# Rework of the block loop: low-rank factors loaded in two batches into idle SBUF, a second stacked-operand buffer, transposes woven into the base matmuls, and the routing steps respread

A Trainium2 kernel in raw Bass, reviewed for correctness before it was run.

## The reference

~~~python
import numpy as np
import jax
import jax.numpy as jnp
def _softmax(x, axis=-1):
    return jax.nn.softmax(x, axis=axis)
def _gelu(x):
    return jax.nn.gelu(x, approximate=True)
def _silu(x):
    return jax.nn.silu(x)
def _sigmoid(x):
    return jax.nn.sigmoid(x)
def _layernorm(x, axis=-1, eps=1e-05):
    m = jnp.mean(x, axis=axis, keepdims=True)
    v = jnp.var(x, axis=axis, keepdims=True)
    return (x - m) / jnp.sqrt(v + eps)
def _scatter_add(tgt, idx, src, axis=0):
    return tgt.at[idx].add(src)
def _segment_sum(src, seg, n):
    return jax.ops.segment_sum(src, seg, n)
kernel_name = 'mk_cond_resid_d2_seqx_r2_c85c95'
def setup_inputs(seed: int=0):
    np.random.seed(seed)
    _w = jnp.asarray
    def _rec_inputs():
        import jax
        import jax.numpy as jnp
        _rk = jax.random.key(seed)
        x = -0.0002928 + 1 * jax.random.normal(jax.random.fold_in(_rk, 1), (8, 512, 512), jnp.float32)
        _lenS = 512 - jax.random.randint(jax.random.fold_in(_rk, 7), (8,), 0, max(1, 512 // 4) + 1, jnp.int32)
        _lenS2 = 512 - jax.random.randint(jax.random.fold_in(_rk, 8), (8,), 0, max(1, 512 // 4) + 1, jnp.int32)
        cond_1024 = -0.00356592 + 0.997978 * jax.random.normal(jax.random.fold_in(_rk, 11), (8, 512), jnp.float32)
        return (x, cond_1024)
    x, cond_1024 = _rec_inputs()
    def _L0_cond_setup():
        import jax, jax.numpy as jnp
        import numpy as np
        B, T, D = (128, 32, 512)
        ADA, INTER, RANK = (512, 512, 8)
        LN_EPS = 1e-05
        def _layernorm(x, g, b):
            mu = jnp.mean(x, axis=-1, keepdims=True)
            var = jnp.var(x, axis=-1, keepdims=True)
            return (x - mu) * jax.lax.rsqrt(var + LN_EPS) * g + b
        key = jax.random.key(seed)
        ks = jax.random.split(key, 9)
        return {'x': jax.random.normal(ks[0], (B, T, D), dtype=jnp.float32), 'ada_emb': jax.random.normal(ks[1], (B, ADA), dtype=jnp.float32), 'base_layer': jax.random.normal(ks[2], (D, D), dtype=jnp.float32), 'w1': jax.random.normal(ks[3], (ADA, INTER), dtype=jnp.float32) * 0.02, 'b1': jnp.zeros((INTER,), dtype=jnp.float32), 'w2': jax.random.normal(ks[4], (INTER, 2 * D * RANK), dtype=jnp.float32) * 0.02, 'b2': jnp.zeros((2 * D * RANK,), dtype=jnp.float32), 'ln_g': jnp.ones((ADA,), dtype=jnp.float32), 'ln_b': jnp.zeros((ADA,), dtype=jnp.float32)}
    _L0_cond_all = _L0_cond_setup()
    _L0_cond_in = {k: v for k, v in _L0_cond_all.items() if k in ('base_layer', 'w1', 'b1', 'w2', 'b2', 'ln_g', 'ln_b')}
    del _L0_cond_all
    def _L1_cond_setup():
        import jax, jax.numpy as jnp
        import numpy as np
        D, HS, HE, E, K = (512, 1024, 512, 8, 2)
        B, T = (4, 512)
        N_SHARED = 1
        key = jax.random.key(seed)
        ks = jax.random.split(key, 9)
        g = lambda k, shape, s: jax.random.normal(k, shape, jnp.float32) * s
        return {'x': g(ks[0], (B, T, D), 1.0), 't_emb': g(ks[1], (B, D), 1.0), 'router_W': g(ks[2], (2 * D, E), 0.01), 'router_bias': jnp.zeros((E,), jnp.float32), 'w1': g(ks[3], (D, HS), 0.02), 'w3': g(ks[4], (D, HS), 0.02), 'w2': g(ks[5], (HS, D), 0.02), 'W1e': g(ks[6], (E, D, HE), 0.02), 'W2e': g(ks[7], (E, HE, D), 0.02)}
    _L1_cond_all = _L1_cond_setup()
    _L1_cond_in = {k: v for k, v in _L1_cond_all.items() if k in ('router_W', 'router_bias', 'w1', 'w3', 'w2', 'W1e', 'W2e')}
    del _L1_cond_all
    return {'x': x, 'cond_1024': cond_1024, 'L0_cond_base_layer': _L0_cond_in['base_layer'], 'L0_cond_w1': _L0_cond_in['w1'], 'L0_cond_b1': _L0_cond_in['b1'], 'L0_cond_w2': _L0_cond_in['w2'], 'L0_cond_b2': _L0_cond_in['b2'], 'L0_cond_ln_g': _L0_cond_in['ln_g'], 'L0_cond_ln_b': _L0_cond_in['ln_b'], 'L1_cond_router_W': _L1_cond_in['router_W'], 'L1_cond_router_bias': _L1_cond_in['router_bias'], 'L1_cond_w1': _L1_cond_in['w1'], 'L1_cond_w3': _L1_cond_in['w3'], 'L1_cond_w2': _L1_cond_in['w2'], 'L1_cond_W1e': _L1_cond_in['W1e'], 'L1_cond_W2e': _L1_cond_in['W2e']}
def reference(x, cond_1024, L0_cond_base_layer, L0_cond_w1, L0_cond_b1, L0_cond_w2, L0_cond_b2, L0_cond_ln_g, L0_cond_ln_b, L1_cond_router_W, L1_cond_router_bias, L1_cond_w1, L1_cond_w3, L1_cond_w2, L1_cond_W1e, L1_cond_W2e):
    import jax
    import jax.numpy as jnp
    def _L0_cond_ref(x, ada_emb, base_layer, w1, b1, w2, b2, ln_g, ln_b):
        import jax, jax.numpy as jnp
        import numpy as np
        B, T, D = (128, 32, 512)
        ADA, INTER, RANK = (512, 512, 8)
        LN_EPS = 1e-05
        def _layernorm(x, g, b):
            mu = jnp.mean(x, axis=-1, keepdims=True)
            var = jnp.var(x, axis=-1, keepdims=True)
            return (x - mu) * jax.lax.rsqrt(var + LN_EPS) * g + b
        b, t, d = x.shape
        ae = _layernorm(ada_emb, ln_g, ln_b)
        h = jax.nn.gelu(ae @ w1 + b1, approximate=False)
        xw = h @ w2 + b2
        x_a, x_b = jnp.split(xw, 2, axis=-1)
        x_a = x_a.reshape(b, d, RANK)
        x_b = x_b.reshape(b, d, RANK)
        layer = base_layer[None, :, :] + jnp.einsum('bdr,bkr->bdk', x_a, x_b)
        out = jnp.einsum('btc,bco->bto', x, layer)
        return x + out
    def _L1_cond_ref(x, t_emb, router_W, router_bias, w1, w3, w2, W1e, W2e):
        import jax, jax.numpy as jnp
        import numpy as np
        D, HS, HE, E, K = (512, 1024, 512, 8, 2)
        B, T = (4, 512)
        N_SHARED = 1
        Bb, Tt, C = x.shape
        xf = x.reshape(-1, C)
        tf = jnp.broadcast_to(t_emb[:, None, :], (Bb, Tt, C)).reshape(-1, C)
        N = xf.shape[0]
        shared = jax.nn.silu(xf @ w1) * (xf @ w3) @ w2
        s = jax.nn.sigmoid((jnp.concatenate([xf, tf], axis=-1) @ router_W).astype(jnp.float32))
        sel_scores = s + router_bias
        _, topk_idx = jax.lax.top_k(sel_scores, K)
        s_sel = jnp.take_along_axis(s, topk_idx, axis=1)
        denom = s_sel.sum(axis=1, keepdims=True)
        gates = jnp.where(denom > 1e-09, s_sel / (denom + 1e-09), 1.0 / K).astype(x.dtype)
        combine = jnp.zeros((N, E), x.dtype).at[jnp.arange(N)[:, None], topk_idx].add(gates)
        h = jax.nn.gelu(jnp.einsum('nc,ech->enh', xf, W1e), approximate=False)
        y = jnp.einsum('enh,ehc->enc', h, W2e)
        routed = jnp.einsum('ne,enc->nc', combine, y)
        return ((shared + routed) / (N_SHARED + K)).reshape(Bb, Tt, C)
    x = x + _L0_cond_ref(x, cond_1024, L0_cond_base_layer, L0_cond_w1, L0_cond_b1, L0_cond_w2, L0_cond_b2, L0_cond_ln_g, L0_cond_ln_b)
    x = x + _L1_cond_ref(x, cond_1024, L1_cond_router_W, L1_cond_router_bias, L1_cond_w1, L1_cond_w3, L1_cond_w2, L1_cond_W1e, L1_cond_W2e)
    return x
_drawn_inputs = setup_inputs
def setup_inputs(seed=0):
    import zlib
    import numpy as np
    out = dict(_drawn_inputs(seed))
    spreads = {'L0_cond_b1': (0.0, 0.398),
     'L0_cond_b2': (0.0, 0.1),
     'L0_cond_ln_g': (1.0, 0.6),
     'L0_cond_ln_b': (0.0, 0.8),
     'L1_cond_router_bias': (0.0, 1.126)}
    factors = {'L1_cond_router_W': 2.698}
    for name, (base, spread) in spreads.items():
        noise = np.random.default_rng([zlib.crc32(name.encode()), seed]).standard_normal(out[name].shape)
        drawn = base * np.exp(spread * noise) if base else spread * noise
        out[name] = jnp.asarray(drawn.astype(out[name].dtype))
    for name, factor in factors.items():
        out[name] = (out[name] * factor).astype(out[name].dtype)
    return out
~~~

## The kernel before

This version passed the check below.

Parts that the change does not touch are left out, as marked.

~~~python
from contextlib import ExitStack
import concourse.bass as bass
from concourse import mybir
ALU = mybir.AluOpType
ACT = mybir.ActivationFunctionType
F32 = mybir.dt.float32
F32R = mybir.dt.float32r
I32 = mybir.dt.int32
U32 = mybir.dt.uint32
AX = mybir.AxisListType.X
ds = bass.ds
P = 128
TOPK = 2
LN_EPS = 1e-5
GATE_EPS = 1e-9
CH = 512
ROW, EROW, LAST = range(3)
COLS = 3
def build(nc, x, cond, base, cw1, cb1, cw2, cb2, ln_g, ln_b, rw, rb, w1, w3, w2, w1e, w2e, out):
    NB, T, D = x.shape
    KC = D // P
    TT = T // P
    HS = w1.shape[1]
    HC = HS // P
    E, _, HE = w1e.shape
    RK = cw2.shape[1] // (2 * D)
    N = NB * T
    NT = N // P
    GR = TT * P
    REGION = N + GR
    QC = 256
    PIECE = KC * QC
    PIECES = (2 * KC * HS + HC * D) // PIECE
    GROUPS_MAX = (N * TOPK + E * (GR - 1)) // GR
    SURE = N * TOPK // GR
    TAB = -(-(GROUPS_MAX + 1) // 8) * 8
    assert NB == 8 and T == D == HE == CH and TT == KC == 4 and E == 8 and HS == 1024 and RK == 8
    EARLY = 2
    CC = P * RK
    LOADS = cw2.shape[1] // CC
    RING = 3
    LOW, SCORES, STACK = 32, 64, 96
    KS = 72
    GB = 2
    GT = GB * TT
    NG = NB // GB
    NF = NB - 2
    HELD, KEPT = 0, 1
    F0 = 2
    xwh_d = nc.dram_tensor("xwh_d", (P, D), F32R, kind="Internal").ap()
    xwl_d = nc.dram_tensor("xwl_d", (P, D), F32R, kind="Internal").ap()
    x1_d = nc.dram_tensor("x1_d", (N, D), F32, kind="Internal").ap()
    xs_d = nc.dram_tensor("xs_d", (E * REGION, D), F32, kind="Internal").ap()
    tab_d = nc.dram_tensor("tab_d", (TAB, COLS), I32, kind="Internal").ap()
    ys_d = nc.dram_tensor("ys_d", (GROUPS_MAX * GR, D), F32, kind="Internal").ap()
    x_view = x.rearrange("b (t p) d -> p (b t) d", p=P)
    x1_view = x1_d.rearrange("(n p) d -> p n d", p=P)
    out_view = out.rearrange("b (t p) d -> p (b t) d", p=P)
    w1e_view = w1e.rearrange("e (k p) n -> p (e k) n", p=P)
    w2e_view = w2e.rearrange("e (k p) n -> p (e k) n", p=P)
    cw2_view = cw2.rearrange("(k p) n -> p k n", p=P)
    cb2_view = cb2.rearrange("(a k p r) -> p a k r", a=2, k=KC, p=P)
    xwh_rows = xwh_d.rearrange("(r a b) n -> a b r n", a=2, b=NB)
    xwl_rows = xwl_d.rearrange("(r a b) n -> a b r n", a=2, b=NB)
    def row_bc(v, parts):
        return v.rearrange("(a n) -> a n", a=1).broadcast_to([parts, v.shape[0]])
    with ExitStack() as ctx:
        def sb(name, shape, dt=F32, where=ctx):
            return where.enter_context(nc.sbuf_tensor(name, shape, dt))
        def sem(name):
            return ctx.enter_context(nc.semaphore(name))
        M = [ctx.enter_context(nc.psum_tensor(f"M{i}", [P, CH], F32)) for i in range(4)]
        K = [ctx.enter_context(nc.psum_tensor(f"K{i}", [P, CH], F32)) for i in range(2)]
        L = ctx.enter_context(nc.psum_tensor("L", [P, CH], F32))
        Rb = ctx.enter_context(nc.psum_tensor("Rb", [P, CH], F32))
        U = K
        V = [L, Rb]
        G = K + V
# ... lines 79 to 81 left out
        CP = M[2:4]
        WP, TP, SP_, XWP = M[2], M[3], L, Rb
        with ExitStack() as st:
# ... lines 85 to 93 left out
            Gm = sb("Gm", [P, NB, E], F32, st)
            XTB = sb("XTB", [P, KC, RK, 2, NB], F32, st)
        with ExitStack() as st:
            sb("up_hold", [P, 3, KC, HS], F32, st)
            x1tok3 = sb("x1tok3", [P, TT, D], F32, st)
            x1tok4 = sb("x1tok4", [P, TT, D], F32, st)
        xtok_b = w2c[:, 0, 2:4, :].rearrange("p k (u d) -> p (k u) d", u=2)
        w13h = sb("w13h", [P, 2, HS // QC, KC, QC], F32R)
        w13l = sb("w13l", [P, 2, HS // QC, KC, QC], F32R)
        with ExitStack() as st:
            bh = sb("bh", [P, KC, D], F32R, st)
            bl = sb("bl", [P, KC, D], F32R, st)
            xtok = sb("xtok", [P, TT, D], F32, st)
# ... lines 107 to 150 left out
        with ExitStack() as st:
            SA = sb("SA", [P, KC, NB, STACK], F32R, st)
            SB = sb("SB", [KS, 2, D], F32R, st)
        x1h = sb("x1h", [P, KC, T], F32R)
        x1l = sb("x1l", [P, KC, T], F32R)
        with ExitStack() as st:
            with ExitStack() as z:
                XW = sb("XW", [P, D], F32, z)
# ... lines 159 to 193 left out
                wraw.append(sb("wraw1", [P, PIECE], F32, z))
            xT.append((sb("xTh2", [P, KC, T], F32R, st), sb("xTl2", [P, KC, T], F32R, st)))
            with ExitStack() as z:
                basep = sb("basep", [P, KC, D], F32, z)
            x1tok7 = sb("x1tok7", [P, TT, D], F32, st)
        heldh, heldl = xT[0]
        x1tok = [x1tok0, x1tok1, x1tok2, x1tok3, x1tok4, x1tok5, x1tok6, x1tok7]
        with ExitStack() as st:
            xr = sb("xr", [P, TT, 4, P], F32, st)
            e1raw = sb("e1raw", [P, KC, HE], F32, st)
            xt = sb("xt", [P, 2, KC, P], F32, st)
            e1h = sb("e1h", [P, KC, HE], F32R, st)
            e1l = sb("e1l", [P, KC, HE], F32R, st)
# ... lines 207 to 302 left out
        S, F = Ffn("s"), Ffn("f")
# ... lines 304 to 330 left out
        gate_f = sem("gate_f")
        acc = sem("acc")
        comb = sem("comb")
        out_st = sem("out_st")
        block = ctx.enter_context(nc.Block())
        D_VAR, D_AE, D_AET, D_HPRE, D_HT, D_TBS, D_TB = 3, 8, 9, 10, 14, 16, 17
        X_AFTER = {1: 0, 2: 1, 4: 2, 5: 3}
        X_LATE = {1: 0, 2: 1, 4: 2, 6: 3}
        LATE = range(EARLY + 1, NB - 1)
        def turned_at(b):
            return X_LATE if b in LATE else X_AFTER
        def closed_at(b):
            return {3: 0, 4: 1, 6: 2, 7: 3} if b in LATE else {2 * t + 1: t for t in range(TT)}
        def x_home(b):
            if b >= 3 and b % 2 == 1:
                return xtok_b, xb_in, (b - 3) // 2
            return xtok, x_in, b if b < 3 else b // 2 + 1
        K_USES = [("x", 0, 0), ("x", 0, 1), ("x", 0, 3)] + [("x", b, t) for b in range(1, NB) for t in range(TT)]
        K_AT = {u: n for n, u in enumerate(K_USES)}
        def k_bank(kind, b, t):
            if (kind, b, t) == ("x", 0, 2):
                return Rb
            return K[K_AT[kind, b, t] % 2]
        def k_free(eng, kind, b, t):
            n = K_AT[kind, b, t] - 2
            if n >= 0:
                was, wb, wt = K_USES[n]
                eng.wait_ge(xt_lo, wb * TT + wt + 1)
        def s_bank(b):
            return Rb if b == 1 else L
        def kept(eng, n):
            eng.wait_ge(*((base_sb, n + 1) if n < EARLY * TT else (tok_sb, n - EARLY * TT + 1)))
        def x1_ready(eng, b):
            eng.wait_ge(*((corr_f, b * TT + TT) if b < EARLY else (tok_sb, (b - EARLY) * TT + TT)))
        def corrected(eng, b):
            eng.wait_ge(corr_ps if b < EARLY else main_ps, b * TT + TT)
        def tok_left(eng, b):
            eng.wait_ge(scat[b], 16 * TT * TOPK)
# ... lines 369 to 372 left out
        H_FREE, Y_FREE, YO_FREE = 2, KC, 16
# ... lines 374 to 398 left out
        def ffn_act(act, ffn, b, none, after={}, amid={}):
            for h in range(HC):
# ... lines 401 to 408 left out
                before(act, ffn, b, h, none)
                nc.scalar.copy(gTh[:, h % 2], slf[:, h % 2]).then_inc(ffn.g_hi, 1)
                if h in after:
                    after[h]()
        def ffn_dve(dve, ffn, b, after={}, amid={}):
            for h in range(HC):
# ... lines 415 to 421 left out
                nc.vector.tensor_tensor(gTl[:, h % 2], slf[:, h % 2], gTh[:, h % 2].bitcast(F32),
                                        ALU.subtract).then_inc(ffn.g_lo, 1)
                if h in after:
                    after[h]()
        def load_piece(sp, n):
# ... lines 427 to 432 left out
            else:
                src = w2.rearrange("(k p) n -> p k n", p=P)[:, n // 3 * 2:n // 3 * 2 + 2, :]
                dst = wraw[n % 2][:].rearrange("p (k c) -> p k c", k=2)
            sp.dma_start(dst, src).then_inc(wraw_in[n % 2], 16)
        def ranks(g):
            if g == NG - 1:
                return M[TT - 1][:, 0:(GT + 1) * E]
            at_ = 2 * GT * E + (g % 2) * (GT + 1) * E
            return Rb[:, at_:at_ + (GT + 1) * E]
        RANK_IN = (3, 4, 6)
        PIECE_AT = {(6, 1): 0, (7, 4): 1}
        PIECE_AFTER = {0: (3, 4), 1: (5, 6), 2: (7, 8), 3: (9,), 4: (10,), 5: (11,)}
        @block.sync
        def _(sp):
            for dst, src in ((craw[:], cond), (lng[:], row_bc(ln_g, 8)), (lnb[:], row_bc(ln_b, 8))):
                sp.dma_start(dst, src).then_inc(small_in, 16)
            for t in range(TT):
                sp.dma_start(xtok[:, t], x_view[:, t, :]).then_inc(x_in[t], 16)
                sp.dma_start(basep[:, t], base[t * P:(t + 1) * P, :]).then_inc(base_in[t], 16)
            for dst, src in ((w1c[:], cw1.rearrange("(k p) n -> p k n", p=P)),
                             (rwr[:], rw.rearrange("(k p) e -> p k e", p=P))):
                sp.dma_start(dst, src).then_inc(net_in, 16)
            sp.dma_start(cb1T[:], cb1.rearrange("(k p) -> p k", p=P), allow_slow_non_contiguous=True).then_inc(net_in, 16)
            def load_net(n):
                if n >= RING:
                    sp.wait_ge(cond_ps, n - RING + 1)
                sp.dma_start(w2c[:, n % RING], cw2_view[:, :, n * CC:(n + 1) * CC]).then_inc(w2c_in[n % RING], 16)
            def load_x(b, t):
                home, landed, _ = x_home(b)
                if b == 3:
                    sp.wait_ge(cond_ps, LOADS - 1)
                else:
                    sp.wait_ge(xt_ps, (b - (1 if b < 3 else 2)) * TT + t + 1)
                sp.dma_start(home[:, t], x_view[:, b * TT + t, :]).then_inc(landed[t], 16)
            def store_tok(b):
                x1_ready(sp, b)
# ... lines 469 to 477 left out
            for dst, src in ((b2v[:, 0], cb2_view[:, 0]),
                             (b2v[:, 1], cb2_view[:, 1]),
                             (rbias[:], row_bc(rb, P))):
                sp.dma_start(dst, src).then_inc(late_in, 16)
            for n in range(2, 6):
                load_net(n)
# ... lines 484 to 632 left out
        def _(pool):
            nc.gpsimd.memset(ident[:], 0.0).then_inc(consts, 1)
            nc.gpsimd.memset(ones[:], 1.0).then_inc(consts, 1)
            pool.wait_ge(consts, 2)
            nc.gpsimd.affine_select(out=ident[:], in_=ident[:], compare_op=ALU.not_equal, fill=1.0, base=0,
                                    pattern=[[-1, P]], channel_multiplier=1).then_inc(consts, 1)
            pool.wait_ge(base_lo, KC)
            nc.gpsimd.affine_select(out=upper[:], in_=ones[:], compare_op=ALU.is_gt, fill=0.0, base=0,
                                    pattern=[[1, P]], channel_multiplier=-1).then_inc(consts, 1)
            nc.gpsimd.iota(iota8[:], pattern=[[1, E]], base=0, channel_multiplier=0,
                           allow_small_or_imprecise_dtypes=True).then_inc(consts, 1)
            nc.gpsimd.iota(iotap[:], pattern=[[1, 1]], base=0, channel_multiplier=1,
                           allow_small_or_imprecise_dtypes=True).then_inc(consts, 1)
            nc.gpsimd.memset(zeros[:], 0.0).then_inc(consts, 1)
            nc.gpsimd.memset(hTz[:], 0.0).then_inc(consts, 1)
            nc.gpsimd.memset(SA[:].bitcast(F32), 0.0).then_inc(consts, 1)
            nc.gpsimd.memset(SB[:].bitcast(F32), 0.0).then_inc(consts, 1)
            nc.gpsimd.memset(XTB[:], 0.0).then_inc(consts, 1)
            nc.gpsimd.memset(stk[:].bitcast(F32), 0.0).then_inc(consts, 1)
            nc.gpsimd.memset(mkE[:], 0.0).then_inc(consts, 1)
            nc.gpsimd.memset(keep[:], 1.0).then_inc(consts, 1)
            pool.wait_ge(consts, 14)
            nc.gpsimd.memset(keep[:, :, 0:1], 0.0).then_inc(consts, 1)
            pool.wait_ge(late_in, 16 * 3)
            for k in range(KC):
                nc.gpsimd.tensor_copy(
                    b2rep[:, k].rearrange("p (r a b) -> p r a b", r=RK, a=2),
                    b2v[:, :, k].rearrange("p a r -> p r a").unsqueeze(3).broadcast_to([P, RK, 2, NB])).then_inc(b2_f, 1)
            def load_factors(b):
                i = b % 2
                if b >= 2:
                    corrected(pool, b - 2)
                alone(pool)
                for rows, src in (((0, RK), xwh_rows), ((RK, 2 * RK), xwh_rows), ((2 * RK, 3 * RK), xwl_rows),
                                  ((LOW, LOW + RK), xwh_rows)):
                    pool.dma_start(SB[rows[0]:rows[1], i], src[1, b]).then_inc(sb_in[i], 16)
            pool.wait_ge(xw_hi, 1)
            alone(pool)
            pool.dma_start(xwh_d, XWh[:]).then_inc(xw_out, 16)
            pool.wait_ge(xw_lo, 1)
            alone(pool)
            pool.dma_start(xwl_d, XWl[:]).then_inc(xw_out, 16)
            pool.wait_ge(consts, 15)
            pool.wait_ge(xw_out, 32)
            for b in range(5):
                load_factors(b)
            for b in range(NB):
                if b in (2, 3, 4):
                    load_factors(b + 3)
                pool.wait_ge(pos_rdy, b // GB + 1)
                x1_ready(pool, b)
                alone(pool)
                for t in range(TT):
                    for k in range(TOPK):
                        c = (b * TT + t) * TOPK + k
                        pool.indirect_dma_start(
                            out=xs_d, out_offset=bass.IndirectOffsetOnAxis(ap=pos_int[:, c:c + 1].bitcast(U32), axis=0),
                            in_=x1tok[b][:, t, :], in_offset=None).then_inc(scat[b], 16)
            pool.wait_ge(tab_in, 16)
            last = value(pool, LAST, 0, GROUPS_MAX - 1, 1)
# ... lines 693 to 698 left out
            def gather(b, m):
                nc.gpsimd.tensor_copy(pos_fix[:], ypos[:, ds(b * (TT * TOPK), TT * TOPK)]).then_inc(pos_f, 1)
                pool.wait_ge(pos_f, m + 1)
                if not (isinstance(m, int) and m == 0):
# ... lines 703 to 715 left out
        def _(act):
            def cut_piece(i):
                act.wait_ge(wraw_in[i % 2], 16 * (i // 2 + 1))
                nc.scalar.copy(piece_of(w13h, w2h, i), wraw[i % 2][:]).then_inc(wsh, 1)
            def xt_hi_(b, t):
                act.wait_ge(xt_ps, b * TT + t + 1)
                if b >= 3 and t == 0:
                    act.wait_ge(s_ps, b - 2)
                    act.wait_ge(main_ps, (b - 3) * TT + TT)
                nc.scalar.copy(xT[b % 3][0][:, :, t * P:(t + 1) * P],
                               k_bank("x", b, t)[:].rearrange("p (c n) -> p c n", c=KC)).then_inc(xt_hi, 1)
            def held_hi_(t):
                act.wait_ge(held_turned, t + 1)
                if t == 0:
                    act.wait_ge(main_ps, (NB - 1) * TT)
                nc.scalar.copy(heldh[:, :, t * P:(t + 1) * P], heldT[:, :, t]).then_inc(held_hi, 1)
            def keep_tok(b, t):
                act.wait_ge(main_ps, b * TT + t + 1)
                if b == 2:
                    act.wait_ge(xw_out, 32)
                nc.scalar.copy(x1tok[b][:, t], base_bank(b, t)[:]).then_inc(base_sb if b < EARLY else tok_sb, 1)
            def st_hi(b):
                act.wait_ge(s_ps, b + 1)
                if b > 0:
                    corrected(act, b - 1)
                nc.scalar.copy(stk[0:LOW + RK], s_bank(b)[0:LOW + RK, :]).then_inc(s_hi, 1)
            def exp_scores(g):
                act.wait_ge(z_sb, g + 1)
                nc.scalar.activation(ex[:], zx[:], ACT.Exp, scale=-1.0).then_inc(ez, 1)
            act.wait_ge(d0, D_VAR)
            nc.scalar.activation(stats[:, 9:10], stats[:, 8:9], ACT.Sqrt).then_inc(a0, 1)
            for k in range(KC):
# ... lines 748 to 757 left out
            act.wait_ge(b2_ps, 1)
            nc.scalar.copy(biasXW[:], TP[:]).then_inc(bias_sb, 1)
            def keep_turned(o):
                act.wait_ge(bt_ps, o + 1)
                nc.scalar.copy(baseT[:, o], (L if o % 2 == 0 else TP)[:]).then_inc(bt_sb, 1)
            for o in range(KC):
                keep_turned(o)
            keep_tok(1, 0)
            act.wait_ge(xw_f, 1)
            nc.scalar.copy(XWh[:].rearrange("p (j c f) -> p c j f", j=4, c=KC),
                           XW[:].rearrange("p (c j f) -> p c j f", j=4, c=KC)).then_inc(xw_hi, 1)
            act.wait_ge(consts, 15)
            act.wait_ge(xtb_sb, 1)
            for at_ in (0, 2 * RK, LOW):
                nc.scalar.copy(SA[:, :, :, at_:at_ + RK],
                               TP[:].rearrange("p (k r a b) -> p a k b r", k=KC, r=RK, a=2)[:, 0]).then_inc(sa_hi, 1)
            keep_tok(1, 1)
            act.wait_ge(weff_ps, 1)
# ... lines 776 to 785 left out
            st_hi(1)
            exp_scores(0)
            for b in range(EARLY, NB):
                if b not in LATE:
                    st_hi(b)
                for h in range(2 * TT):
                    if h in turned_at(b):
                        if b + 1 < NB:
                            xt_hi_(b + 1, turned_at(b)[h])
                        else:
                            held_hi_(X_AFTER[h])
                    if b in LATE and h == 1:
                        st_hi(b)
                    if h in closed_at(b):
                        keep_tok(b, closed_at(b)[h])
                    if h == (4 if b in LATE else 3) and b % 2 == 1:
                        exp_scores(b // 2)
# ... lines 803 to 806 left out
            def cut_kept():
                for c in range(KC):
                    act.wait_ge(kept_turned, TT)
                    if c == 0:
                        act.wait_ge(main_ps, NB * TT)
                    nc.scalar.copy(x1h[:, c], keptT[:, c].rearrange("p t n -> p (t n)")).then_inc(x1_hi, 1)
            def cut_e1(g, m):
                act.wait_ge(e1_in, g * 16 + 16)
                if not first(g):
                    act.wait_ge(h_ps, g * KC - KC + m + 1)
                cols = slice(m * P, (m + 1) * P)
                nc.scalar.copy(e1h[:, :, cols], e1raw[:, :, cols]).then_inc(e1_hi, 1)
            def cut_e2(g, m):
                act.wait_ge(e2_in, g * 16 + 16)
                act.wait_ge(y_ps, g * TT + Y_FREE)
                nc.scalar.copy(e2h[:, m], e2raw[:, m]).then_inc(e2_hi, 1)
            def cut_x(g, t):
                act.wait_ge(xt_f, g * TT + t + 1)
                if first(g):
                    act.wait_ge(S.v_ps, 2 * HC)
                else:
                    act.wait_ge(h_ps, g * KC)
                nc.scalar.copy(x1h[:, :, t * P:(t + 1) * P], xt[:, t % 2]).then_inc(xg_hi, 1)
            def gelu(g, m):
                act.wait_ge(h_ps, g * KC + m + 1)
# ... lines 832 to 834 left out
                act.wait_ge(y_ps, g * TT + Y_FREE)
                nc.scalar.copy(hTh[:, m], hg[:, m % 2]).then_inc(ht_hi, 1)
            def keep_y(g, t):
                act.wait_ge(y_ps, g * TT + (t + 1 + Y_FREE))
                act.wait_ge(y_out[t // 2], g * 16 + YO_FREE)
                nc.scalar.copy(yo[:, t], G[t][:]).then_inc(y_sb, 1)
            def cut_x1(b):
                for c in range(KC):
# ... lines 843 to 953 left out
        def _(dve):
# ... lines 955 to 960 left out
            def cut_piece(i):
# ... lines 962 to 968 left out
                tt(piece_of(w13l, w2l, i), wraw[i % 2][:], piece_of(w13h, w2h, i).bitcast(F32),
                   ALU.subtract).then_inc(wsl, 1)
            def xt_lo_(b, t):
                dve.wait_ge(xt_hi, b * TT + t + 1)
                cols = slice(t * P, (t + 1) * P)
                tt(xT[b % 3][1][:, :, cols], k_bank("x", b, t)[:].rearrange("p (c n) -> p c n", c=KC),
                   xT[b % 3][0][:, :, cols].bitcast(F32), ALU.subtract).then_inc(xt_lo, 1)
            def st_lo(b):
                dve.wait_ge(s_hi, b + 1)
                rows = slice(LOW, LOW + RK)
                tt(stk[rows], s_bank(b)[rows, :], stk[rows].bitcast(F32), ALU.subtract).then_inc(s_lo, 1)
            def held_lo_(t):
                dve.wait_ge(held_hi, t + 1)
                cols = slice(t * P, (t + 1) * P)
                tt(heldl[:, :, cols], heldT[:, :, t], heldh[:, :, cols].bitcast(F32), ALU.subtract).then_inc(held_lo, 1)
            def turn_held(t):
                dve.wait_ge(held_in, 64)
                if t == 0:
# ... lines 987 to 1009 left out
            def base_lo_(k):
                dve.wait_ge(base_hi, k + 1)
                by = dict(j=4, c=KC)
                tt(bl[:, k].rearrange("p (j c f) -> p c j f", **by), basep[:, k].rearrange("p (c j f) -> p c j f", **by),
                   bh[:, k].bitcast(F32).rearrange("p (j c f) -> p c j f", **by), ALU.subtract).then_inc(base_lo, 1)
            for k in range(KC):
                add_diag(k)
# ... lines 1017 to 1048 left out
            xt_lo_(1, 3)
            dve.wait_ge(cond_ps, LOADS)
            dve.wait_ge(bias_sb, 1)
            tt(XW[:], XWP[:], biasXW[:], ALU.add).then_inc(xw_f, 1)
# ... lines 1053 to 1057 left out
            tt(XWl[:].rearrange("p (j c f) -> p c j f", **by), XW[:].rearrange("p (c j f) -> p c j f", **by),
               XWh[:].bitcast(F32).rearrange("p (j c f) -> p c j f", **by), ALU.subtract).then_inc(xw_lo, 1)
            dve.wait_ge(g_ps, 1)
            dve.wait_ge(masked, 2)
# ... lines 1062 to 1064 left out
            tt(SA[:, :, :, RK:2 * RK], xt_[:, 0].rearrange("p k r b -> p k b r"),
               SA[:, :, :, 0:RK].bitcast(F32), ALU.subtract).then_inc(sa_lo, 1)
            dve.wait_ge(sa_hi, 4)
            tt(SA[:, :, :, SCORES + E:SCORES + 2 * E],
               WP[:, 0:KC * NB * E].rearrange("p (k b e) -> p k b e", k=KC, b=NB),
               SA[:, :, :, SCORES:SCORES + E].bitcast(F32), ALU.subtract).then_inc(sa_lo, 1)
            nr = [0]
            def step_r(ins):
# ... lines 1073 to 1083 left out
                ins.then_inc(zt_sb, 1)
            def add_condition(g):
                dve.wait_ge(zt_sb, g * GB + GB)
                link_r(tt(zx[:], zz[:, :, 0:E], zz[:, :, E:2 * E], ALU.add))
                v = zx[:].rearrange("p (b t) e -> p b t e", b=GB)
                tt(v, v, tb[:, g * GB:(g + 1) * GB].unsqueeze(2).broadcast_to([P, GB, TT, E]), ALU.add).then_inc(z_sb, 1)
            def choose(g):
                dve.wait_ge(late_in, 16 * 3)
                dve.wait_ge(ez, g + 1)
                link_r(ts(ex[:], ex[:], 1.0, None, ALU.add))
                link_r(nc.vector.reciprocal(sx[:], ex[:]))
                link_r(tt(zx[:], sx[:], rbias[:].unsqueeze(1).broadcast_to([P, GT, E]), ALU.add))
                for t in range(GT):
                    (step_r if t < GT - 1 else link_r)(nc.vector.max(mx[:, t], zx[:, t]))
                for t in range(GT):
                    (step_r if t < GT - 1 else link_r)(nc.vector.max_index(mi[:, t], mx[:, t], zx[:, t]))
            def mark(g):
                link_r(nc.vector.tensor_copy(mx[:], mi[:]))
                link_r(tt(msk[:], iota8[:].unsqueeze(1).unsqueeze(1).broadcast_to([P, GT, TOPK, E]),
                          mx[:, :, 0:TOPK].unsqueeze(3).broadcast_to([P, GT, TOPK, E]), ALU.is_equal))
                link_r(tt(mkE[:, :, 1:GT + 1].rearrange("p e t -> p t e"), msk[:, :, 0], msk[:, :, 1], ALU.add))
                nc.vector.tensor_tensor_scan(pre[:].rearrange("p e t -> p (e t)"), keep[:].rearrange("p e t -> p (e t)"),
                                             mkE[:].rearrange("p e t -> p (e t)"), 0.0, ALU.mult, ALU.add
                                             ).then_inc(masks, 1)
            def weigh(g):
                link_r(tt(tk[:], msk[:], sx[:].unsqueeze(2).broadcast_to([P, GT, TOPK, E]), ALU.mult))
                link_r(nc.vector.tensor_reduce(
# ... lines 1111 to 1140 left out
            add_condition(0)
            for b in range(EARLY, NB):
                if b not in LATE:
                    st_lo(b)
                    turn(b)
                for h in range(2 * TT):
                    if h in turned_at(b):
                        if b + 1 < NB:
                            xt_lo_(b + 1, turned_at(b)[h])
                        else:
                            held_lo_(X_AFTER[h])
                    if b in LATE and h == 1:
                        st_lo(b)
                        turn(b)
                    if b == 6 and h in X_AFTER:
                        turn_held(X_AFTER[h])
                    if b % 2 == 1 and h == (3 if b in LATE else 2):
                        add_condition(b // 2)
                    if h == (6 if b in LATE else 5) and (b == EARLY or b % 2 == 1):
                        choose(b // 2 if b > EARLY else 0)
                        mark(b // 2 if b > EARLY else 0)
                        weigh(b // 2 if b > EARLY else 0)
                    if (b, h) in PIECE_AT:
                        cut_piece(PIECE_AT[b, h])
                    if h == 4 and b in RANK_IN:
                        places(RANK_IN.index(b))
            cut_piece(2)
            def last_places():
# ... lines 1169 to 1175 left out
            def cut_kept():
                for c in range(KC):
                    dve.wait_ge(x1_hi, c + 1)
                    tt(x1l[:, c], keptT[:, c].rearrange("p t n -> p (t n)"), x1h[:, c].bitcast(F32),
                       ALU.subtract).then_inc(x1_lo, 1)
            def turn_rows(g, t):
                dve.wait_ge(xr_in, g * 64 + 64)
# ... lines 1183 to 1186 left out
            def cut_x(g, t):
                dve.wait_ge(xg_hi, g * TT + t + 1)
                cols = slice(t * P, (t + 1) * P)
                tt(x1l[:, :, cols], xt[:, t % 2], x1h[:, :, cols].bitcast(F32), ALU.subtract).then_inc(xg_lo, 1)
            def cut_e1(g, m):
                dve.wait_ge(e1_hi, g * KC + m + 1)
                cols = slice(m * P, (m + 1) * P)
                tt(e1l[:, :, cols], e1raw[:, :, cols], e1h[:, :, cols].bitcast(F32),
                   ALU.subtract).then_inc(e1_lo, 1)
            def cut_e2(g, m):
                dve.wait_ge(e2_hi, g * KC + m + 1)
                tt(e2l[:, m], e2raw[:, m], e2h[:, m].bitcast(F32), ALU.subtract).then_inc(e2_lo, 1)
            def cut_h(g, m):
                dve.wait_ge(ht_hi, g * KC + m + 1)
                tt(hTl[:, m], hg[:, m % 2], hTh[:, m].bitcast(F32), ALU.subtract).then_inc(ht_lo, 1)
            after = {h: lambda h=h: [cut_piece(n) for n in PIECE_AFTER[h]] for h in PIECE_AFTER}
            between = {5: turn_kept, 6: cut_kept}
# ... lines 1204 to 1303 left out
            def cut_block(b):
                for c in range(KC):
                    dve.wait_ge(xf_hi, b * KC + c + 1)
                    tt(x1l[:, c], x1raw[:, c].rearrange("p t n -> p (t n)"), x1h[:, c].bitcast(F32),
                       ALU.subtract).then_inc(xf_lo, 1)
            turn_block(0)
            cut_block(0)
# ... lines 1311 to 1322 left out
        def _(pe):
            mm = nc.tensor.matmul
            def mm3(o, ah, al, bh_, bl_, start, stop):
                mm(o, ah, bh_, start=start, stop=False)
                mm(o, ah, bl_, start=False, stop=False)
                return mm(o, al, bh_, start=False, stop=stop)
            def turn8(dst, at_, src, k):
                return nc.tensor.transpose(dst[:, at_ + k * 8:at_ + (k + 1) * 8], src[:, k * P:(k + 1) * P], ident[0:8, 0:8])
            def xtr(b, t):
                home, landed, nth = x_home(b)
                pe.wait_ge(landed[t], 16 * nth + 16)
                if (b, t) != (0, 2):
                    k_free(pe, "x", b, t)
                bank = k_bank("x", b, t)
                for c in range(KC):
                    last_mm = nc.tensor.transpose(bank[:, c * P:(c + 1) * P], home[:, t, c * P:(c + 1) * P], ident[:])
                last_mm.then_inc(xt_ps, 1)
            def base_half(b, t, half):
                n = b * TT + t
                bank, (xh, xl) = base_bank(b, t), xT[b % 3]
                if half == 0:
                    pe.wait_ge(xt_lo, n + 1)
                    if b == 1:
                        kept(pe, t if t < 2 else n - 2)
                    elif b == 2:
                        if t < 2:
                            kept(pe, n - 2)
                        else:
                            pe.wait_ge(corr_f, EARLY * TT)
                    else:
                        kept(pe, n - 4)
                rows = slice(t * P, (t + 1) * P)
                for c in (2 * half, 2 * half + 1):
                    mm(bank[:], xh[:, c, rows], bh[:, c], start=(c == 0), stop=False)
                    mm(bank[:], xl[:, c, rows], bh[:, c], start=False, stop=False)
                    last_mm = mm(bank[:], xh[:, c, rows], bl[:, c], start=False, stop=(c == KC - 1 and b < EARLY))
                if half == 1 and b < EARLY:
                    last_mm.then_inc(main_ps, 1)
            def pair(t, c, between=lambda n: None):
                xh, xl = xT[0]
                rows = slice(t * P, (t + 1) * P)
                pe.wait_ge(xt_hi, t + 1)
                pe.wait_ge(base_hi, c + 1)
# ... lines 1366 to 1371 left out
                last_mm = mm(M[t][:], xh[:, c, rows], bl[:, c], start=False, stop=(c == KC - 1))
                if c == KC - 1:
                    last_mm.then_inc(main_ps, 1)
                between(2)
            def low(b, t, bank, start):
                pe.wait_ge(s_lo, b + 1)
                pe.wait_ge(sb_in[b % 2], 64 * (b // 2 + 1))
                return mm(bank[:], stk[0:KS, t * P:(t + 1) * P], SB[:, b % 2], start=start, stop=True)
            def close(b, t):
                low(b, t, base_bank(b, t), False).then_inc(main_ps, 1)
            def corr(b, t):
                n = b * TT + t
                if n >= 2:
                    pe.wait_ge(corr_f, n - 1)
                low(b, t, CP[n % 2], True).then_inc(corr_ps, 1)
            def scores(b):
                xh, xl = xT[b % 3]
# ... lines 1389 to 1391 left out
                if b >= 2:
                    pe.wait_ge(s_lo, 1 if b == 2 else b)
                    pe.wait_ge(zt_sb, 1 if b == 2 else b)
                for k in range(KC):
# ... lines 1396 to 1398 left out
            def rank(g):
# ... lines 1400 to 1405 left out
                mm(o, upper[:], mkE[:, :, 1:GT + 2], start=True, stop=False)
                mm(o, ones[:], pre[:, :, 0:GT + 1], start=False, stop=True).then_inc(rank_ps, 1)
            def cond_net(n):
                pe.wait_ge(w2c_in[n % RING], 16 * (n // RING + 1))
                part, cc = n // KC, n % KC
                w = w2c[:, n % RING].rearrange("p k (c r) -> p k r c", r=RK)
                for j in range(2):
                    for k in range(KC):
                        for q in range(4):
                            last_mm = mm(Rb[32 * q:32 * q + 32, cc * P:(cc + 1) * P], hTz[:, k, 2 * j + part],
                                         w[:, k, 2 * q + j], start=(n == 0 and j == 0 and k == 0),
                                         stop=(n == LOADS - 1 and j == 1 and k == KC - 1), tile_position=(0, 32 * q))
                last_mm.then_inc(cond_ps, 1)
            def turn_base(o):
                bank = L if o % 2 == 0 else TP
# ... lines 1421 to 1528 left out
            corr(1, 3)
            base_half(2, 1, 1)
            for b in range(EARLY, NB):
                if b not in LATE:
                    scores(b)
                for h in range(2 * TT):
                    if b > EARLY or h >= TT:
                        base_half(b, h // 2, h % 2)
                    if h in turned_at(b):
                        if b + 1 < NB:
                            xtr(b + 1, turned_at(b)[h])
                    if b in LATE and h == 1:
                        scores(b)
                    if h in closed_at(b):
                        close(b, closed_at(b)[h])
                    if h == 3 and b in RANK_IN:
                        rank(RANK_IN.index(b))
            def ffn(S, b, xh, xl, banks, x_ready, sum_free, w13_ready=lambda h, i: None, w2_ready=lambda h: None, ups_first=False,
                    before_sums=lambda: None):
                def sums(h):
# ... lines 1549 to 1638 left out
_INS = ['x', 'cond_1024', 'L0_cond_base_layer', 'L0_cond_w1', 'L0_cond_b1', 'L0_cond_w2', 'L0_cond_b2', 'L0_cond_ln_g',
        'L0_cond_ln_b', 'L1_cond_router_W', 'L1_cond_router_bias', 'L1_cond_w1', 'L1_cond_w3', 'L1_cond_w2',
        'L1_cond_W1e', 'L1_cond_W2e']
_OUTS = [((8, 512, 512), 'float32')]
def kernel(**inputs):
# ... lines 1644 to 1649 left out
    for name in _INS:
        a = _np.ascontiguousarray(inputs[name])
        arrays[f"in_{name}_dram"] = a
        args.append(nc.dram_tensor(f"in_{name}_dram", a.shape, _mybir.dt.from_np(a.dtype), kind="ExternalInput").ap())
    for i, (shape, dtype) in enumerate(_OUTS):
        dt = _mybir.dt.from_np(_np.dtype(dtype))
        args.append(nc.dram_tensor(f"out_{i}_dram", shape, dt, kind="ExternalOutput").ap())
# ... lines 1657 to 1661 left out
~~~

## The change

The correction factors for blocks 2 to 7 are loaded once into a buffer `SBx` placed in the spent `w2c` ring, so Pool no longer reloads two slots behind the tensor engine. The stacked operand gets a twin, `stkb`, so blocks b and b-1 are staged in different buffers. The transposes of the next block are issued between the matmuls of `base_half`. The vector engine's selection work is split into `rate`, `choose` and `mark`/`weigh` at different half steps.

~~~diff
--- before.py
+++ after.py
@@ -59,10 +59,10 @@
     w1e_view = w1e.rearrange("e (k p) n -> p (e k) n", p=P)
     w2e_view = w2e.rearrange("e (k p) n -> p (e k) n", p=P)
     cw2_view = cw2.rearrange("(k p) n -> p k n", p=P)
     cb2_view = cb2.rearrange("(a k p r) -> p a k r", a=2, k=KC, p=P)
-    xwh_rows = xwh_d.rearrange("(r a b) n -> a b r n", a=2, b=NB)
-    xwl_rows = xwl_d.rearrange("(r a b) n -> a b r n", a=2, b=NB)
+    xwh_rows = xwh_d.rearrange("(r a b) n -> a r b n", a=2, b=NB)
+    xwl_rows = xwl_d.rearrange("(r a b) n -> a r b n", a=2, b=NB)
     def row_bc(v, parts):
         return v.rearrange("(a n) -> a n", a=1).broadcast_to([parts, v.shape[0]])
     with ExitStack() as ctx:
         def sb(name, shape, dt=F32, where=ctx):
@@ -96,8 +96,14 @@
         with ExitStack() as st:
             sb("up_hold", [P, 3, KC, HS], F32, st)
             x1tok3 = sb("x1tok3", [P, TT, D], F32, st)
             x1tok4 = sb("x1tok4", [P, TT, D], F32, st)
+        with ExitStack() as st:
+            sb("piece_hold", [P, KC * QC], F32, st)
+            stkb = sb("stkb", [KS, D], F32R, st)
+        with ExitStack() as st:
+            sb("ring_hold", [P, 2 * KC * CC + KC * QC], F32, st)
+            SBx = sb("SBx", [KS, NB - EARLY, D], F32R, st)
         xtok_b = w2c[:, 0, 2:4, :].rearrange("p k (u d) -> p (k u) d", u=2)
         w13h = sb("w13h", [P, 2, HS // QC, KC, QC], F32R)
         w13l = sb("w13l", [P, 2, HS // QC, KC, QC], F32R)
         with ExitStack() as st:
@@ -196,8 +202,9 @@
             with ExitStack() as z:
                 basep = sb("basep", [P, KC, D], F32, z)
             x1tok7 = sb("x1tok7", [P, TT, D], F32, st)
         heldh, heldl = xT[0]
+        stks = [stk, stkb]
         x1tok = [x1tok0, x1tok1, x1tok2, x1tok3, x1tok4, x1tok5, x1tok6, x1tok7]
         with ExitStack() as st:
             xr = sb("xr", [P, TT, 4, P], F32, st)
             e1raw = sb("e1raw", [P, KC, HE], F32, st)
@@ -333,14 +340,17 @@
         comb = sem("comb")
         out_st = sem("out_st")
         block = ctx.enter_context(nc.Block())
         D_VAR, D_AE, D_AET, D_HPRE, D_HT, D_TBS, D_TB = 3, 8, 9, 10, 14, 16, 17
-        X_AFTER = {1: 0, 2: 1, 4: 2, 5: 3}
-        X_LATE = {1: 0, 2: 1, 4: 2, 6: 3}
+        HELD_AT = {1: 0, 2: 1, 4: 2, 5: 3}
         LATE = range(EARLY + 1, NB - 1)
-        def turned_at(b):
-            return X_LATE if b in LATE else X_AFTER
+        def turned_in(b):
+            if b == NB - 1:
+                return {}
+            return {2: 0, 3: 1, 5: 2, 7: 3} if b in LATE else {4: 0, 5: 1, 6: 2, 7: 3}
         def closed_at(b):
+            if b == EARLY:
+                return {4: 0, 5: 1, 6: 2, 7: 3}
             return {3: 0, 4: 1, 6: 2, 7: 3} if b in LATE else {2 * t + 1: t for t in range(TT)}
         def x_home(b):
             if b >= 3 and b % 2 == 1:
                 return xtok_b, xb_in, (b - 3) // 2
@@ -438,9 +448,9 @@
             if g == NG - 1:
                 return M[TT - 1][:, 0:(GT + 1) * E]
             at_ = 2 * GT * E + (g % 2) * (GT + 1) * E
             return Rb[:, at_:at_ + (GT + 1) * E]
-        RANK_IN = (3, 4, 6)
+        CHOSEN_IN, RANK_IN = (2, 3, 5), (3, 4, 6)
         PIECE_AT = {(6, 1): 0, (7, 4): 1}
         PIECE_AFTER = {0: (3, 4), 1: (5, 6), 2: (7, 8), 3: (9,), 4: (10,), 5: (11,)}
         @block.sync
         def _(sp):
@@ -657,29 +667,27 @@
             for k in range(KC):
                 nc.gpsimd.tensor_copy(
                     b2rep[:, k].rearrange("p (r a b) -> p r a b", r=RK, a=2),
                     b2v[:, :, k].rearrange("p a r -> p r a").unsqueeze(3).broadcast_to([P, RK, 2, NB])).then_inc(b2_f, 1)
-            def load_factors(b):
-                i = b % 2
-                if b >= 2:
-                    corrected(pool, b - 2)
+            pool.wait_ge(cond_ps, LOADS - 1)
+            nc.gpsimd.memset(SBx[:].bitcast(F32), 0.0).then_inc(consts, 1)
+            nc.gpsimd.memset(stkb[:].bitcast(F32), 0.0).then_inc(consts, 1)
+            def load_factors(home, blocks, landed):
                 alone(pool)
                 for rows, src in (((0, RK), xwh_rows), ((RK, 2 * RK), xwh_rows), ((2 * RK, 3 * RK), xwl_rows),
                                   ((LOW, LOW + RK), xwh_rows)):
-                    pool.dma_start(SB[rows[0]:rows[1], i], src[1, b]).then_inc(sb_in[i], 16)
+                    pool.dma_start(home[rows[0]:rows[1]], src[1][:, blocks]).then_inc(landed, 16)
             pool.wait_ge(xw_hi, 1)
             alone(pool)
             pool.dma_start(xwh_d, XWh[:]).then_inc(xw_out, 16)
             pool.wait_ge(xw_lo, 1)
             alone(pool)
             pool.dma_start(xwl_d, XWl[:]).then_inc(xw_out, 16)
-            pool.wait_ge(consts, 15)
+            pool.wait_ge(consts, 17)
             pool.wait_ge(xw_out, 32)
-            for b in range(5):
-                load_factors(b)
+            load_factors(SB, slice(0, EARLY), sb_in[0])
+            load_factors(SBx, slice(EARLY, NB), sb_in[1])
             for b in range(NB):
-                if b in (2, 3, 4):
-                    load_factors(b + 3)
                 pool.wait_ge(pos_rdy, b // GB + 1)
                 x1_ready(pool, b)
                 alone(pool)
                 for t in range(TT):
@@ -735,11 +743,13 @@
                     act.wait_ge(xw_out, 32)
                 nc.scalar.copy(x1tok[b][:, t], base_bank(b, t)[:]).then_inc(base_sb if b < EARLY else tok_sb, 1)
             def st_hi(b):
                 act.wait_ge(s_ps, b + 1)
-                if b > 0:
-                    corrected(act, b - 1)
-                nc.scalar.copy(stk[0:LOW + RK], s_bank(b)[0:LOW + RK, :]).then_inc(s_hi, 1)
+                if b == 1:
+                    act.wait_ge(consts, 17)
+                if b > 1:
+                    corrected(act, b - 2)
+                nc.scalar.copy(stks[b % 2][0:LOW + RK], s_bank(b)[0:LOW + RK, :]).then_inc(s_hi, 1)
             def exp_scores(g):
                 act.wait_ge(z_sb, g + 1)
                 nc.scalar.activation(ex[:], zx[:], ACT.Exp, scale=-1.0).then_inc(ez, 1)
             act.wait_ge(d0, D_VAR)
@@ -788,13 +798,12 @@
             for b in range(EARLY, NB):
                 if b not in LATE:
                     st_hi(b)
                 for h in range(2 * TT):
-                    if h in turned_at(b):
-                        if b + 1 < NB:
-                            xt_hi_(b + 1, turned_at(b)[h])
-                        else:
-                            held_hi_(X_AFTER[h])
+                    if h in turned_in(b):
+                        xt_hi_(b + 1, turned_in(b)[h])
+                    if b == NB - 1 and h in HELD_AT:
+                        held_hi_(HELD_AT[h])
                     if b in LATE and h == 1:
                         st_hi(b)
                     if h in closed_at(b):
                         keep_tok(b, closed_at(b)[h])
@@ -975,9 +984,9 @@
                    xT[b % 3][0][:, :, cols].bitcast(F32), ALU.subtract).then_inc(xt_lo, 1)
             def st_lo(b):
                 dve.wait_ge(s_hi, b + 1)
                 rows = slice(LOW, LOW + RK)
-                tt(stk[rows], s_bank(b)[rows, :], stk[rows].bitcast(F32), ALU.subtract).then_inc(s_lo, 1)
+                tt(stks[b % 2][rows], s_bank(b)[rows, :], stks[b % 2][rows].bitcast(F32), ALU.subtract).then_inc(s_lo, 1)
             def held_lo_(t):
                 dve.wait_ge(held_hi, t + 1)
                 cols = slice(t * P, (t + 1) * P)
                 tt(heldl[:, :, cols], heldT[:, :, t], heldh[:, :, cols].bitcast(F32), ALU.subtract).then_inc(held_lo, 1)
@@ -1086,16 +1095,17 @@
                 dve.wait_ge(zt_sb, g * GB + GB)
                 link_r(tt(zx[:], zz[:, :, 0:E], zz[:, :, E:2 * E], ALU.add))
                 v = zx[:].rearrange("p (b t) e -> p b t e", b=GB)
                 tt(v, v, tb[:, g * GB:(g + 1) * GB].unsqueeze(2).broadcast_to([P, GB, TT, E]), ALU.add).then_inc(z_sb, 1)
-            def choose(g):
+            def rate(g):
                 dve.wait_ge(late_in, 16 * 3)
                 dve.wait_ge(ez, g + 1)
                 link_r(ts(ex[:], ex[:], 1.0, None, ALU.add))
                 link_r(nc.vector.reciprocal(sx[:], ex[:]))
                 link_r(tt(zx[:], sx[:], rbias[:].unsqueeze(1).broadcast_to([P, GT, E]), ALU.add))
                 for t in range(GT):
                     (step_r if t < GT - 1 else link_r)(nc.vector.max(mx[:, t], zx[:, t]))
+            def choose(g):
                 for t in range(GT):
                     (step_r if t < GT - 1 else link_r)(nc.vector.max_index(mi[:, t], mx[:, t], zx[:, t]))
             def mark(g):
                 link_r(nc.vector.tensor_copy(mx[:], mi[:]))
@@ -1143,24 +1153,31 @@
                 if b not in LATE:
                     st_lo(b)
                     turn(b)
                 for h in range(2 * TT):
-                    if h in turned_at(b):
-                        if b + 1 < NB:
-                            xt_lo_(b + 1, turned_at(b)[h])
-                        else:
-                            held_lo_(X_AFTER[h])
+                    if h in turned_in(b):
+                        xt_lo_(b + 1, turned_in(b)[h])
+                    if b == NB - 1 and h in HELD_AT:
+                        held_lo_(HELD_AT[h])
                     if b in LATE and h == 1:
                         st_lo(b)
                         turn(b)
-                    if b == 6 and h in X_AFTER:
-                        turn_held(X_AFTER[h])
+                    if b == 6 and h in HELD_AT:
+                        turn_held(HELD_AT[h])
                     if b % 2 == 1 and h == (3 if b in LATE else 2):
                         add_condition(b // 2)
-                    if h == (6 if b in LATE else 5) and (b == EARLY or b % 2 == 1):
-                        choose(b // 2 if b > EARLY else 0)
-                        mark(b // 2 if b > EARLY else 0)
-                        weigh(b // 2 if b > EARLY else 0)
+                    if b == NB - 1 and h == 5:
+                        rate(NG - 1)
+                        choose(NG - 1)
+                        mark(NG - 1)
+                        weigh(NG - 1)
+                    if b in CHOSEN_IN and h == 5:
+                        rate(CHOSEN_IN.index(b))
+                    if b in CHOSEN_IN and h == 6:
+                        choose(CHOSEN_IN.index(b))
+                    if b - 1 in CHOSEN_IN and h == 0:
+                        mark(CHOSEN_IN.index(b - 1))
+                        weigh(CHOSEN_IN.index(b - 1))
                     if (b, h) in PIECE_AT:
                         cut_piece(PIECE_AT[b, h])
                     if h == 4 and b in RANK_IN:
                         places(RANK_IN.index(b))
@@ -1327,18 +1344,22 @@
                 mm(o, ah, bl_, start=False, stop=False)
                 return mm(o, al, bh_, start=False, stop=stop)
             def turn8(dst, at_, src, k):
                 return nc.tensor.transpose(dst[:, at_ + k * 8:at_ + (k + 1) * 8], src[:, k * P:(k + 1) * P], ident[0:8, 0:8])
+            def xtr_part(b, t, c):
+                home, landed, nth = x_home(b)
+                if c == 0:
+                    pe.wait_ge(landed[t], 16 * nth + 16)
+                    if (b, t) != (0, 2):
+                        k_free(pe, "x", b, t)
+                bank = k_bank("x", b, t)
+                last_mm = nc.tensor.transpose(bank[:, c * P:(c + 1) * P], home[:, t, c * P:(c + 1) * P], ident[:])
+                if c == KC - 1:
+                    last_mm.then_inc(xt_ps, 1)
             def xtr(b, t):
-                home, landed, nth = x_home(b)
-                pe.wait_ge(landed[t], 16 * nth + 16)
-                if (b, t) != (0, 2):
-                    k_free(pe, "x", b, t)
-                bank = k_bank("x", b, t)
                 for c in range(KC):
-                    last_mm = nc.tensor.transpose(bank[:, c * P:(c + 1) * P], home[:, t, c * P:(c + 1) * P], ident[:])
-                last_mm.then_inc(xt_ps, 1)
-            def base_half(b, t, half):
+                    xtr_part(b, t, c)
+            def base_half(b, t, half, between=lambda n: None):
                 n = b * TT + t
                 bank, (xh, xl) = base_bank(b, t), xT[b % 3]
                 if half == 0:
                     pe.wait_ge(xt_lo, n + 1)
@@ -1351,12 +1372,16 @@
                             pe.wait_ge(corr_f, EARLY * TT)
                     else:
                         kept(pe, n - 4)
                 rows = slice(t * P, (t + 1) * P)
-                for c in (2 * half, 2 * half + 1):
+                for i in range(2):
+                    c = 2 * half + i
                     mm(bank[:], xh[:, c, rows], bh[:, c], start=(c == 0), stop=False)
+                    between(3 * i)
                     mm(bank[:], xl[:, c, rows], bh[:, c], start=False, stop=False)
+                    between(3 * i + 1)
                     last_mm = mm(bank[:], xh[:, c, rows], bl[:, c], start=False, stop=(c == KC - 1 and b < EARLY))
+                    between(3 * i + 2)
                 if half == 1 and b < EARLY:
                     last_mm.then_inc(main_ps, 1)
             def pair(t, c, between=lambda n: None):
                 xh, xl = xT[0]
@@ -1374,10 +1399,11 @@
                     last_mm.then_inc(main_ps, 1)
                 between(2)
             def low(b, t, bank, start):
                 pe.wait_ge(s_lo, b + 1)
-                pe.wait_ge(sb_in[b % 2], 64 * (b // 2 + 1))
-                return mm(bank[:], stk[0:KS, t * P:(t + 1) * P], SB[:, b % 2], start=start, stop=True)
+                pe.wait_ge(sb_in[0 if b < EARLY else 1], 64)
+                factors = SB[:, b] if b < EARLY else SBx[:, b - EARLY]
+                return mm(bank[:], stks[b % 2][0:KS, t * P:(t + 1) * P], factors, start=start, stop=True)
             def close(b, t):
                 low(b, t, base_bank(b, t), False).then_inc(main_ps, 1)
             def corr(b, t):
                 n = b * TT + t
@@ -1531,13 +1557,13 @@
             for b in range(EARLY, NB):
                 if b not in LATE:
                     scores(b)
                 for h in range(2 * TT):
+                    def between(n, b=b, h=h):
+                        if h in turned_in(b) and 1 <= n <= KC:
+                            xtr_part(b + 1, turned_in(b)[h], n - 1)
                     if b > EARLY or h >= TT:
-                        base_half(b, h // 2, h % 2)
-                    if h in turned_at(b):
-                        if b + 1 < NB:
-                            xtr(b + 1, turned_at(b)[h])
+                        base_half(b, h // 2, h % 2, between)
                     if b in LATE and h == 1:
                         scores(b)
                     if h in closed_at(b):
                         close(b, closed_at(b)[h])
~~~

## The check

The check is the build for the chip, then a run in the instruction-level simulator with its race detector on. The run must end, and the outputs must be finite and agree with the reference within bounds. The ways it can end:

A. it passes
B. a data race: two accesses to the same memory (SBUF, PSUM or DRAM) that nothing orders, a PSUM bank conflict among them
C. a semaphore race: a wait that different increments can meet, or an increment or clear that is not ordered with a wait and can change what the wait sees
D. deadlock or hang: instructions wait on each other for ever, whether the build finds the cycle, the simulator stops, or the run times out
E. NaN or inf turns up in an output or on the way
F. wrong values: finite, but they differ from the reference by more than the check allows
G. a read of memory that was never written or still holds another tile's data, or an access out of bounds
H. the build refuses the kernel: no space, an operand or instruction that the hardware rules do not allow, or a check of the builder such as low-precision accumulation
I. the chip stops the program with an error

## The review, before the run

**Aliased storage (most risk).** Offsets below are in floats and take `w2c` as first at this base, which fits `up_hold` being exactly its size.
- `w2c` covers 0–12288, with 4096 per ring slot. Later `w13h` covers 0–8192 and `w13l` covers 8192–16384.
- `piece_hold` is 1024, so `stkb` sits at 1024–1536. That is slot 0, k=1, clear of `xtok_b` at 2048–4096.
- `ring_hold` is 2·4096+1024 = 9216, so `SBx` sits at 9216–12288, inside slot 2.

*First use.* `LOADS` is 8. Slot 0 carries loads 0, 3, 6 and slot 2 carries 2, 5. `pool.wait_ge(cond_ps, LOADS - 1)` means nets 0–6 are done, so both places are dead before the memsets. Load 7 goes to slot 1.

*Last use.* `PIECE_AT` cuts only pieces 0 and 1 in the loop.
- Piece 0 takes `w13h` 0–1024 and `w13l` 8192–9216, exactly the held parts.
- Piece 1 should take the second weight's first quarter, at 4096 and 12288.
- `stkb` lies in piece 3, and `SBx` in pieces 3, 6 and 9. These are cut from `PIECE_AFTER`, after the loop.
- ACT has by then passed `keep_tok(7, 3)`, which waits for `main_ps` 32, the last `close`. DVE reads ACT's high part for its subtraction, so it should inherit that order.

This rests on the left-out `piece_of` and on the `w2c` position, so it deserves the least trust.

**consts.** Fifteen increments come first, then `SBx` and `stkb` make 17, all from Pool in order. Pool waits for 17 before the factor DMAs. ACT waits for 17 in `st_hi(1)`, the first write of `stkb`. Rows 40–72 and the gap rows are zeroed before PE reads 72 rows.

**sb_in.** Four DMAs of 16 go to each semaphore, and `low` waits for 64 on index 0 or 1. Each wait is the full total, so no partial count can satisfy it.

**Factor shapes.** `src[1][:, blocks]` is [8, 2, 512] or [8, 6, 512], matching `home[rows]`. Row r·16+8+b is the same DRAM row as before. `SB[:, b]` and `SBx[:, b - EARLY]` pick the right block.

**stks reuse.** `st_hi(b)` waits `corrected(act, b - 2)`: `corr_ps` 4 for b=2, 8 for b=3, then `main_ps` 12, 16, 20, 24. The last reader of the same buffer is block b-2. `scores` still waits for `s_lo` and `zt_sb` before rewriting `L`.

**Weaker ACT wait.** The next writes after `st_hi` carry their own waits. `xt_hi_` waits for `main_ps` of the block three back, and `keep_tok` waits for its own close.

**Transposes.** `between` fires for n=1..4 as c=0..3, one `xt_ps` increment per tile, in the old order. Block 2 has `base_half` only for h≥4, and `turned_in(2)` uses 4–7, so none is dropped. `k_free` for (3,0) needs `xt_lo` 11, already met; (4,0) needs 15, given in block 2 at h=6. They write banks K while the open sums are in M. The Trainium skill's PSUM page limits a first-matmul clear to its own bank, so the sums survive.

**Deadlock.**
- Block 2: `close(2, 0)` at h=4 needs `st_lo(2)` and `sb_in[1]`. Neither depends on later PE work.
- Block 3: `scores(3)` → `st_hi`/`st_lo` at h=1 → `close(3, 0)` at h=3. `rank(0)` needs `mark(0)`, which DVE runs at h=0. `places(0)` at h=4 follows the rank.
- `rate(1)` at h=5 needs `exp_scores(1)`, which follows `close(3, 1)` at h=4.
- Blocks 4 to 6 repeat this. Block 7 keeps the old held positions in `HELD_AT`.

**Routing buffers.** `mark(g)` runs in blocks 3, 4, 6, 7, always after `places(g-1)`, whose rank has finished reading `mkE` and `pre`. `zx` is rewritten by `add_condition(1)` at (3,3), after `choose(0)`. `sx` is rewritten by `rate(1)` at (3,5), after `weigh(0)`. `rate` and `choose` each end in `link_r`, so the split keeps same-engine ordering.

**Numerics.** The same products are summed in the same order within each bank.

**Left over.** A use of `X_AFTER` or `turned_at` in unseen lines would break the build; every visible use is replaced.

Chances: A 0.79, B 0.08, C 0.02, D 0.04, E 0.01, F 0.02, G 0.01, H 0.02, I 0.01.

Forecast: A

## The result

The version passed the check. It also gave the right result on a Trainium2 chip.

## Why

The run passed and the chip gave the right result. No run with a part left out is shown, so every "would have" below was not run.

**Storage shared by old and new buffers.** `stkb` and `SBx` lie in what was `w2c`. Counted in floats from the start of `w2c` (taken as the common base, on lines left out), `stkb` covers 1024–1536 and `SBx` covers 9216–12288.
- The last nets to read slots 0 and 2 are 6 and 5. `pool.wait_ge(cond_ps, LOADS - 1)` waits for 7 increments, so nets 0 to 6 are done before the memsets. Net 7 reads slot 1.
- That wait adds no cycle. Pool's next wait, `xw_hi`, already follows `dve.wait_ge(cond_ps, LOADS)`, which is a later point.
- `xtok_b` takes floats 2048–4096 of slot 0, clear of `stkb`.
- `sb("piece_hold", [P, KC * QC], F32, st)` keeps the first 1024 floats free. `PIECE_AT` cuts piece 0 in block 6, and its high part goes there.
- Had `stkb` started at the base, it would have shared storage with that copy, while block 7 had still to write and read it.
- The pieces that cover the new buffers come from `PIECE_AFTER`, behind ACT's `keep_tok(7, 3)`, which waits for `main_ps` 32.

**Zeroing before the factor loads.** Fifteen `consts` increments come first, and the two new memsets make 17. `pool.wait_ge(consts, 17)` stands before the factor DMAs. With the old 15, no printed wait would have put the memset of `SBx` before the data landing in it. ACT waits for 17 in `st_hi(1)`, its first write to `stkb`.

**Factor counts and layout.** Each of the two loads is four DMAs of 16 on its own semaphore, and `low` waits for 64, the whole total. The rearranged view gives [8, 2, 512] and [8, 6, 512], the shapes of the row slices of `SB` and `SBx`. Indexing by `SB[:, b]` and `SBx[:, b - EARLY]` needs no further reuse of a slot. Hence the old per-block `corrected(pool, b - 2)` could go.

**Two stacked operands.** Block b writes `stks[b % 2]`, last read for block b-2. `corrected(act, b - 2)` waits for `corr_ps` 4 and 8 for blocks 2 and 3, then `main_ps` 12, 16, 20 and 24. With one buffer, the wait on b-2 would not itself cover PE's reads for block b-1. From block 2 on the wait on `s_ps` covers them too, because PE issues `scores(b)` after the last `close` or `corr` of block b-1; for block 1 that order is on lines left out. `scores` still waits on `s_lo` before it writes the score bank again.

**Woven transposes.** `between` acts for n = 1 to 4, so `xtr_part` runs for c = 0 to 3, with one `xt_ps` increment at c = 3. Block 2 runs `base_half` only for h ≥ 4, and `turned_in(2)` names 4 to 7. Keys below 4 would have dropped tiles and left ACT waiting for `xt_ps`. The transposes write the K banks, and by the Trainium skill's PSUM page a first matmul clears bits only in its own bank. The open sums elsewhere therefore survive.

**Routing order.** In code order DVE runs `choose(0)` in block 2 at h=6, `mark(0)` and `weigh(0)` in block 3 at h=0, `add_condition(1)` at h=3 and `rate(1)` at h=5. So `zx` and `sx` are rewritten only after their readers. `mark(0)` needs nothing from `rank(0)`, which PE issues at h=3 of block 3.

**Not settled.** The bodies of `piece_of`, `link_r`, `step_r` and `alone` and the exact place of `w2c` are not printed. The pass supports the reading above but does not isolate which wait is needed. No timing is shown.

## On a chip

A simulator pass leaves open whether real DMA landing times and engine overlap keep to the same orders. The Trainium skill's DMA page says that only a DMA's full increment means all its data has landed, and here `low` waits for the full 64. The reported chip result was right, but nothing shown says how many runs it covers.

## The review in hindsight

The forecast was right. The step that decided it was laying out `stkb` and `SBx` in floats against `w2c`, then against the pieces cut inside and after the loop. That showed that `piece_hold` and the extra `KC * QC` step round exactly the part that piece 0 fills.

Two steps were thin. Under "Deadlock" it says "Neither depends on later PE work" without following Pool's new wait on `cond_ps`. The conclusion holds because `xw_f`, which leads to `xw_hi`, already waits for all of `LOADS`.

The line "Rows 40–72 and the gap rows are zeroed before PE reads 72 rows" is loose for `stkb`. `st_hi` copies rows 0 to 39 from PSUM over the zeros, so rows 24 to 31 hold bank contents. They contribute nothing because the matching rows of `SB` and `SBx` stay zero, and the bank rows come from columns of `SA` that are zeroed and that no visible line fills. Neither point changes the outcome.

## What to carry to other kernels

When a change puts a new buffer into space that an earlier phase has left, compute its offsets and check both ends: the last reader of the old contents, and the first writer of whatever takes the space next. When one buffer becomes two and the reuse wait moves back by one trip, check that every write and read picks the buffer by the same parity. When memsets are added before a DMA, recount the semaphore total at every wait that has to cover them. When work is hung on callbacks inside another loop, check that the host call really runs at every key.
